# A change to a kernel

A Trainium2 kernel in raw Bass. Each change is traced through the code before it is run; then its result is given, and at the end why.

## The inputs

From the reference program:

~~~python
kernel_name = 'mk_decoder_preln_d1_seqx_r8_4acd30'
~~~

The reference program's inputs, by name, type and shape:

~~~text
x: float32 [32, 56, 256]
ctx_2048: float32 [32, 1500, 256]
mask_BxS2_ik0: int32 [32, 1500]
L0_attn_gamma: float32 [256]
L0_attn_Wq: float32 [256, 2048]
L0_attn_Wkv: float32 [256, 256]
L0_attn_Wo: float32 [2048, 256]
L0_xattn_Wq: float32 [256, 256]
L0_xattn_bq: float32 [256]
L0_xattn_Wk: float32 [256, 256]
L0_xattn_bk: float32 [256]
L0_xattn_Wv: float32 [256, 256]
L0_xattn_bv: float32 [256]
L0_xattn_Wo: float32 [256, 256]
L0_xattn_bo: float32 [256]
L0_xattn_ln_gamma: float32 [256]
L0_xattn_ln_beta: float32 [256]
L0_xattn_residual_scale: float32 []
L0_ffn_gate_w: float32 [1024, 256]
L0_ffn_gate_b: float32 [1024]
L0_ffn_val_w: float32 [1024, 256]
L0_ffn_val_b: float32 [1024]
L0_ffn_out_w: float32 [256, 1024]
L0_ffn_out_b: float32 [256]
~~~

## The kernel

This version passes the check below. Parts that the changes do not touch are left out, as marked.

~~~python
from contextlib import ExitStack
import numpy as np
import concourse.bass as bass
from concourse import mybir
from concourse.alu_op_type import AluOpType as ALU
F32 = mybir.dt.float32
F32R = mybir.dt.float32r
BF16 = mybir.dt.bfloat16
I32 = mybir.dt.int32
ACT = mybir.ActivationFunctionType
X = mybir.AxisListType.X
P = 128
BATCH, S, D = 32, 56, 256
T_CTX = 1500
DC = D // P
ROWS = 2 * S
PAIRS = BATCH // 2
AH, DH = 16, 128
XH, HD = 16, 16
HG, HJ = 4, 4
HR, HE = 4, 2
HID = 4 * D
EPS = 1e-5
GROUP = 4
GROUPS = BATCH // GROUP
GP = GROUP // 2
GR = GROUP * S
AU = AH // 2
# ... lines 29 to 35 stand in the diff
CT = CHUNK // TILE
BC = T_CTX // CHUNK
BT = T_CTX // TILE
PC = 2 * BC
PT = 2 * BT
QW = DC * HE * S
NT = PT // 2
BN = BT // 2
# ... lines 44 to 48 left out
VW = 2 * HD
ROUND = 12582912.0
LIMIT_LO, LIMIT_HI = float(np.exp(-50.0)), float(np.exp(50.0))
# ... lines 52 to 57 left out
    def __init__(self, eng, sem, base=0):
        self.eng, self.sem, self.base, self.n = eng, sem, base, 0
# ... lines 60 to 69 left out
def block_a(nc, dram, keep, early):
    rows, queries, gate_q, val_q, out_q, w_scale = keep
    w_raw = early.raw
    ctx = ExitStack()
    with ctx:
        def sb(name, shape, dt=F32):
# ... lines 76 to 83 stand in the diff
        gamma = sb("gamma", [P, DC])
        cos = sb("cos", [P, S])
# ... lines 86 to 98 left out
        rstd2 = sb("rstd2", [ROWS, PAIRS])
        minus_half = sb("minus_half", [ROWS, PAIRS])
# ... lines 101 to 107 stand in the diff
        keyT = [sb(f"keyT{n}", [P, GROUP, S]) for n in range(2)]
        values = [sb(f"values{n}", [P, GP, DH]) for n in range(2)]
        qT = [sb(f"qT{n}", [P, AU, GROUP, 2, SP]) for n in range(2)]
        masked = sb("masked", [P, AU, 2, S])
        maxima = sb("maxima", [P, AU, 2])
        probs = sb("probs", [P, AU, 2, SP])
        sums = sb("sums", [P, AU, 2])
        probsT = [sb(f"probsT{n}", [P, AU // 2, 2, S]) for n in range(2)]
        outT = sb("outT", [P, AH, ROWS])
        unit_ps = [ctx.enter_context(nc.psum_tensor(f"unit_ps{n}", [P, 512], F32)) for n in range(RING)]
        score_ps = ctx.enter_context(nc.psum_tensor("a_score_ps", [P, 2, 512], F32))
        turn_ps = ctx.enter_context(nc.psum_tensor("turn_ps", [P, AU // 2, P], F32))
        out_ps = ctx.enter_context(nc.psum_tensor("out_ps", [P, 2, 512], F32))
        x_in = [sem(f"x_in{n}") for n in range(2)]
        early_zero = sem("early_zero")
        idle_set = sem("idle_set")
        early_w_in = sem("early_w_in")
        early_in = sem("early_in")
        early_ctx_in = [sem(f"early_ctx_in{n}") for n in range(2)]
# ... lines 127 to 134 left out
        pads_set = sem("pads_set")
# ... lines 136 to 143 left out
        rstd2_ready = sem("rstd2_ready")
        normed2_ready = sem("normed2_ready")
# ... lines 146 to 151 stand in the diff
        rot_ready = sem("rot_ready")
        v_ready = sem("v_ready")
# ... lines 154 to 170 left out
        for p in range(PAIRS):
# ... lines 172 to 177 left out
            if j and g + 2 < GROUPS:
                units += [("norm", g + 2)]
# ... lines 180 to 186 left out
            if j and g + 2 < GROUPS:
                units += [("kv", g + 2)]
# ... lines 189 to 194 stand in the diff
            return unit_free[UNIT[name] % RING]
        block = ctx.enter_context(nc.Block())
        @block.sync
        def _(sp):
            x = dram["x"].rearrange("(n r) d -> r n d", r=ROWS)
            w = dram["attn_Wq"].rearrange("(c p) n -> p c n", p=P)
            sp.dma_start(rows[:, 0:2 * GP, :], x[:, 0:2 * GP, :]).then_inc(x_in[0], 16)
            for to, of in ((ident, dram["c_ident"]), (gamma, dram["attn_gamma"])):
                sp.dma_start(to[:, :], of).then_inc(small_in, 16)
            sp.dma_start(w_kv[:, :, :], dram["attn_Wkv"].rearrange("(c p) n -> p c n", p=P)).then_inc(wkv_in, 16)
            for to, of in ((cos, dram["c_cos"]), (sin, dram["c_sin"]), (causal, dram["c_causal"])):
                sp.dma_start(to[:, :], of).then_inc(small_in, 16)
            for n in range(4):
                sp.dma_start(w_q[:, :, 512 * n:512 * n + 512], w[:, :, 512 * n:512 * n + 512]).then_inc(wq_in[n], 16)
            sp.dma_start(rows[:, 2 * GP:PAIRS, :], x[:, 2 * GP:PAIRS, :]).then_inc(x_in[1], 16)
            sp.dma_start(w_o[:, :, :], dram["attn_Wo"].rearrange("(h p) n -> p h n", p=P)).then_inc(wo_in, 16)
            sp.dma_start(w_xq[:, :, :], dram["xattn_WqT"].rearrange("(c p) n -> p c n", p=P)).then_inc(small2_in, 16)
            sp.dma_start(b_xq[:, :], dram["xattn_bq"]).then_inc(small2_in, 16)
            for n, (src, how, _) in enumerate(W):
                if n:
                    sp.wait_ge(raw_used, n)
                c = src.shape[0] // P
# ... lines 217 to 231 stand in the diff
            nc.gpsimd.memset(early.idle[:, :], 0.0).then_inc(idle_set, 1)
            nc.gpsimd.memset(minus_half[:, :], -0.5).then_inc(ones_set, 1)
            for n in range(2):
                nc.gpsimd.memset(xnT[n][:, :, :, S:SP], 0.0).then_inc(pads_set, 1)
            for n in range(2):
                nc.gpsimd.memset(qT[n][:, :, :, :, S:SP], 0.0).then_inc(pads_set, 1)
# ... lines 238 to 244 stand in the diff
                w = GR if name[0] == "kv" else 2 * GR
                pool.wait_ge(swap_ready, r + 1)
                nc.gpsimd.tensor_tensor(swapped[r % 4][:, 0:w].rearrange("p (n s) -> p n s", s=S),
                                        swapped[r % 4][:, 0:w].rearrange("p (n s) -> p n s", s=S),
                                        sin[:, :].unsqueeze(1).to_broadcast([P, w // S, S]), ALU.mult).then_inc(sin_ready, 1)
# ... lines 250 to 252 left out
                  .then_inc(rstd2_ready, 1)
            def power1(g):
# ... lines 255 to 260 stand in the diff
            power1(1)
            for u in range(AU):
# ... lines 263 to 265 left out
            sines(("kv", 1))
            for p in range(PAIRS):
                g, j = divmod(p, GP)
# ... lines 269 to 274 stand in the diff
                    power(p - 1)
                if p == PAIRS - 1:
                    early.split_low(nc, pool, early_high)
# ... lines 278 to 283 stand in the diff
        @block.vector
        def _(dve):
            chain = Chain(dve, step_a)
            def norm_stats(first, last):
                for p in range(first, last):
                    chain.inc(nc.vector.bn_stats(stats[:, p, :], rows[:, p, :]))
                chain.wait()
                for p in range(first, last):
                    chain.inc(nc.vector.bn_aggr(moments[:, p, :], stats[:, p, :]))
                chain.wait()
                nc.vector.tensor_scalar(var_eps[:, first:last], moments[:, first:last, 1], 1.0 + EPS, EPS * EPS,
                                        ALU.mult, ALU.add).then_inc(var_ready, 1)
            def norm_rows(g):
                dve.wait_ge(rstd_ready, g + 1)
                for k in range(GP):
# ... lines 299 to 304 stand in the diff
                n = w // S
                def by_row(t):
                    return t.rearrange("p (n s) -> p n s", s=S)
                if name[0] == "kv":
# ... lines 309 to 311 left out
                chain.inc(nc.vector.tensor_tensor(by_row(by_cos[r % 2][:, 0:w]), by_row(bank(name)[:, 0:w]),
                                                  cos[:, :].unsqueeze(1).to_broadcast([P, n, S]), ALU.mult))
                chain.wait()
                nc.vector.sem_inc(free(name), 1)
# ... lines 316 to 324 left out
            def less_max(p):
# ... lines 326 to 331 left out
                nc.vector.sem_inc(scores_read, 1)
                chain(nc.vector.tensor_reduce(maxima[:, :, :], masked[:, :, :, :], X, ALU.max))
                nc.vector.tensor_tensor(masked[:, :, :, :], masked[:, :, :, :],
                                        maxima[:, :, :].unsqueeze(3).to_broadcast([P, AU, 2, S]),
                                        ALU.subtract).then_inc(masked_ready, 1)
            def normalise(p):
# ... lines 338 to 340 left out
                nc.vector.tensor_tensor(probs[:, :, :, 0:S], probs[:, :, :, 0:S],
                                        sums[:, :, :].unsqueeze(3).to_broadcast([P, AU, 2, S]),
                                        ALU.mult).then_inc(probs_ready_a, 1)
            def residual(p):
                dve.wait_ge(unit_filled, UNIT[("y", p)] + 1)
                chain(nc.vector.tensor_tensor(rows[:, p, :], bank(("y", p))[0:ROWS, 0:D], rows[:, p, :], ALU.add))
                nc.vector.sem_inc(free(("y", p)), 1)
# ... lines 348 to 350 left out
            def norm2_rows(p):
                dve.wait_ge(rstd2_ready, p + 1)
                nc.vector.tensor_scalar(normed2[:, :], rows[:, p, :], moments2[:, p, 0:1], rstd2[:, p:p + 1],
                                        ALU.subtract, ALU.mult).then_inc(normed2_ready, 1)
            def quantise(n, part):
# ... lines 356 to 359 left out
                elif part == 1:
                    name = ("total", n)
                    dve.wait_ge(unit_filled, UNIT[name] + 1)
                    chain(nc.vector.tensor_scalar(w_scale[:, n:n + 1], bank(name)[:, 0:1], 1.0 / (D * HID), 1e-5,
                                                  ALU.mult, ALU.max))
                    nc.vector.sem_inc(free(name), 1)
                    chain(nc.vector.reciprocal(w_inv[:, n:n + 1], w_scale[:, n:n + 1]))
                    chain.inc(nc.vector.tensor_scalar(w_raw[:, :], w_raw[:, :], w_inv[:, n:n + 1], ROUND, ALU.mult, ALU.add))
                elif part == 2:
# ... lines 369 to 371 left out
                      .then_inc(raw_used, 1)
            dve.wait_ge(x_in[0], 16)
# ... lines 374 to 380 stand in the diff
            norm_rows(1)
            for u in range(1, half):
# ... lines 383 to 385 left out
            for u in range(half, AU):
                rotary(("q", 0, u))
            rotary(("kv", 1))
            for p in range(PAIRS):
                g, j = divmod(p, GP)
                more = [("q", g + 1, AU // 2 * j + k) for k in range(AU // 2)] if g + 1 < GROUPS else []
                less_max(p)
                for name in more[0:1]:
                    rotary(name)
# ... lines 395 to 400 stand in the diff
                    norm_stats(GP * (g + 3), GP * (g + 4))
                for n in range(3):
# ... lines 403 to 412 left out
                if j and g + 2 < GROUPS:
                    rotary(("kv", g + 2))
                if p == PAIRS - 1:
                    early.set_up(nc, dve, chain, early_w_high, early_in)
# ... lines 417 to 419 left out
        def _(act):
            def normed_out(g):
# ... lines 422 to 432 stand in the diff
                act.wait_ge(unit_filled, UNIT[name] + 1)
                if r >= 4:
                    act.wait_ge(rot_ready, r - 3)
                nc.scalar.copy(swapped[r % 4][0:64, 0:w], bank(name)[64:128, 0:w])
                ins = nc.scalar.copy(swapped[r % 4][64:128, 0:w], bank(name)[0:64, 0:w])
                ins.then_inc(swap_ready, 1)
                if name[0] == "kv":
                    g = name[1]
                    nc.scalar.copy(values[g % 2][:, :, :].rearrange("p k n -> p (k n)"), bank(name)[:, D:2 * D])\
                      .then_inc(v_ready, 1)
            def exps(p):
                act.wait_ge(masked_ready, p + 1)
                nc.scalar.activation(probs[:, :, :, 0:S], masked[:, :, :, :], ACT.Exp, scale=DH ** -0.5).then_inc(exp_ready, 1)
# ... lines 446 to 454 left out
            def normed2_out(p):
                name = ("norm2", p)
                act.wait_ge(unit_filled, UNIT[name] + 1)
                nc.scalar.copy(xn2T[:, :, :].rearrange("p c s -> p (c s)"), bank(name)[:, 0:DC * ROWS]).then_inc(xn2T_ready, 1)
                act.wait_ge(xn2T_ready, p + 1)
                nc.scalar.sem_inc(free(name), 1)
            def queries_out(p):
                name = ("xq", p)
                act.wait_ge(unit_filled, UNIT[name] + 1)
                for n in range(DC):
                    nc.scalar.activation(queries[:, n, p * ROWS:(p + 1) * ROWS], bank(name)[:, n * ROWS:(n + 1) * ROWS],
                                         ACT.Identity, bias=b_xq[:, n:n + 1]).then_inc(xq_ready, 1)
                act.wait_ge(xq_ready, DC * (p + 1))
# ... lines 468 to 475 stand in the diff
                if u == half:
                    normed_out(1)
                swap(("q", 0, u))
            swap(("kv", 1))
            act.wait_ge(small2_in, 16 * SMALL2)
            for p in range(PAIRS):
                g, j = divmod(p, GP)
                more = [("q", g + 1, AU // 2 * j + k) for k in range(AU // 2)] if g + 1 < GROUPS else []
# ... lines 484 to 488 left out
                if p == PAIRS - 1:
                    early.split_high(nc, act, early_w_in, early_w_high, early_ctx_in[0], early_high)
                for name in more[1:2]:
# ... lines 492 to 497 stand in the diff
                out_half(p, 0, 0)
# ... lines 499 to 506 left out
                if j and g + 2 < GROUPS:
                    swap(("kv", g + 2))
# ... lines 509 to 512 left out
        def _(pe):
            def begin(name):
                n = UNIT[name]
# ... lines 516 to 518 left out
            def norm_turn(g):
                to = begin(("norm", g))
                pe.wait_ge(normed_ready, GP * (g + 1))
                for c in range(DC):
                    for k in range(GP):
                        at = c * GR + k * ROWS
                        ins = nc.tensor.transpose(to[:, at:at + ROWS], normed[g % 2][:, k, c * P:(c + 1) * P],
                                                  ident[0:ROWS, 0:ROWS])
# ... lines 527 to 552 stand in the diff
                pe.wait_ge(rot_ready, ROT[("kv", g)] + 1)
                if p:
                    pe.wait_ge(scores_read, p)
                for u in range(AU):
                    pe.wait_ge(rot_ready, ROT[("q", g, u)] + 1)
                    for b in range(2):
                        for h in range(2):
                            ins = nc.tensor.matmul(score_ps[SP * h:SP * h + SP, b, u * S:(u + 1) * S],
                                                   qT[g % 2][:, u, 2 * j + b, h, :], keyT[g % 2][:, 2 * j + b, :],
                                                   start=True, stop=True, skip_group_check=True)
# ... lines 563 to 583 left out
            def out_rows(p):
                to = begin(("y", p))
# ... lines 586 to 590 left out
                ins.then_inc(unit_filled, 1)
            def norm2_turn(p):
                to = begin(("norm2", p))
# ... lines 594 to 597 left out
                ins.then_inc(unit_filled, 1)
            def cross_q(p):
                to = begin(("xq", p))
# ... lines 601 to 606 left out
                ins.then_inc(unit_filled, 1)
            def total(n):
                to = begin(("total", n))
                pe.wait_ge(ones_set, 2)
                pe.wait_ge(w_sums, n + 1)
                nc.tensor.matmul(to[:, 0:1], ones[:, :], w_sum[:, n:n + 1], start=True, stop=True).then_inc(unit_filled, 1)
            def spare(bank, n):
                keep_clock(nc, early.idle, bank, n)
# ... lines 615 to 617 left out
            spare(turn_bank, 20)
            pe.wait_ge(small_in, 16 * SMALL)
# ... lines 620 to 626 stand in the diff
                    norm_turn(1)
                if u % 2 == 0:
# ... lines 629 to 631 left out
            for p in range(PAIRS):
                g, j = divmod(p, GP)
                more = [AU // 2 * j + k for k in range(AU // 2)] if g + 1 < GROUPS else []
# ... lines 635 to 678 left out
def context_chunk(dram, x):
    c = x % BC
    return dram["ctxT"][x // BC].rearrange("(k p) t -> p k t", p=P)[:, :, c * CHUNK:(c + 1) * CHUNK]
def keep_clock(nc, idle, bank, n):
    for _ in range(n):
        nc.tensor.matmul(bank, idle[:, 0:P], idle[:, :], start=True, stop=True)
class Early:
    def __init__(self, sb):
        self.raw = sb("raw_early", [P, DC * HID])
# ... lines 688 to 729 stand in the diff
        for k in range(2):
            nc.scalar.copy(self.w_h[:, k, :, :], self.w_f[:, k, :, :]).then_inc(w_high, 1)
        act.wait_ge(ctx_in, 16)
        for k in range(DC):
            nc.scalar.copy(self.high[:, k, :], self.ring(0)[:, k, :]).then_inc(high_ready, 1)
    def split_low(self, nc, pool, high_ready):
        for k in range(DC):
            pool.wait_ge(high_ready, k + 1)
            nc.gpsimd.tensor_tensor(self.low[:, k, :], self.ring(0)[:, k, :], self.high[:, k, :].bitcast(F32), ALU.subtract)
    def spread_queries(self, nc, pool, queries):
        for n in range(2):
            for k in range(DC):
                nc.gpsimd.tensor_tensor(
                    self.spread[n][:, k, :, :],
                    queries[:, k, n * S:(n + 1) * S].unsqueeze(1).to_broadcast([P, HE, S]),
                    self.head_of[:, :].unsqueeze(2).to_broadcast([P, HE, S]), ALU.mult)
    def set_up(self, nc, dve, chain, w_high, loaded):
        dve.wait_ge(w_high, 2)
        for k in range(2):
# ... lines 749 to 755 stand in the diff
def block_b(nc, dram, out, keep, early):
    rows, queries, gate_q, val_q, out_q, w_scale = keep
    ctx = ExitStack()
    with ctx:
        def sb(name, shape, dt=F32):
            return ctx.enter_context(nc.sbuf_tensor(name, shape, dt))
        def sem(name):
            return ctx.enter_context(nc.semaphore(name))
        raw = [early.ring(0), early.ring(1), sb("raw2", [P, DC, CHUNK])]
# ... lines 765 to 773 stand in the diff
        sums = sb("sums_b", [P, 2, HG // 2, S])
        totals = sb("totals", [P, 2, HG // 2, S])
        heads = sb("heads", [P, HG // 2, 2, S])
        delta = sb("delta", [ROWS, D])
        x3 = sb("x3", [ROWS, D])
        x3_bias = sb("x3_bias", [ROWS, D])
        z3 = sb("z3", [ROWS, D])
# ... lines 781 to 789 left out
        xq = sb("xq", [ROWS, D], BF16)
        xqT = sb("xqT", [P, DC, ROWS], BF16)
        gate = sb("gate", [ROWS, HID])
        sig = sb("sig", [ROWS, HID])
        hidden = sb("hidden", [ROWS, HID])
        hq = sb("hq", [ROWS, HID], BF16)
        hqT = sb("hqT", [P, HID // P, ROWS], BF16)
        y_out = sb("y_out", [ROWS, D])
        score_ps = ctx.enter_context(nc.psum_tensor("score_ps", [P, HR, 512], F32))
        proj_ps = [ctx.enter_context(nc.psum_tensor(f"proj_ps{n}", [P, 512], F32)) for n in range(2)]
# ... lines 800 to 805 stand in the diff
        piece_ready = sem("piece_ready")
        keys_ready = sem("keys_ready")
# ... lines 808 to 832 left out
        def wait_chunk(eng, ring, load_n):
            loads = load_n - 1 if ring < 2 else load_n
            if loads:
                eng.wait_ge(ctx_in[ring], 16 * loads)
# ... lines 837 to 839 left out
        @block.sync
        def _(sp):
# ... lines 842 to 847 stand in the diff
            def body(i, first, last):
                for c in range(PC):
                    if last and c >= 3:
                        break
                    if PC * i + c:
                        sp.wait_ge(low_ready, DC * (PC * i + c))
                    load(c % 3, 2 * i + 1 + c // BC, c)
                if not first:
# ... lines 856 to 861 left out
            sp.wait_ge(out_stored, 16 * PAIRS)
        @block.gpsimd
        def _(pool):
# ... lines 865 to 868 left out
            def split_low(x, ring, load_n, r):
                for k in range(DC):
                    pool.wait_ge(high_ready, DC * (x - 1) + k + 1)
                    wait_chunk(pool, ring, load_n)
                    nc.gpsimd.tensor_tensor(low[r][:, k, :], raw[ring][:, k, :], high[r][:, k, :].bitcast(F32),
                                            ALU.subtract).then_inc(low_ready, 1)
            def spread_queries(n, r):
                for k in range(DC):
                    nc.gpsimd.tensor_tensor(
                        spread[r][:, k, :, :],
# ... lines 879 to 884 stand in the diff
                nc.gpsimd.tensor_tensor(x3_bias[:, :], x3[:, :], out_b[:, :], ALU.add).then_inc(bias_ready, 1)
            def power(n):
                pool.wait_ge(var_ready, n + 1)
                nc.gpsimd.tensor_tensor(rstd[:, :], var_eps[:, :], minus_half[:, :], ALU.pow).then_inc(rstd_ready, 1)
            def body(i, first, last):
                for c in range(PC):
                    if not (last and c >= PC - 2):
                        pool.wait_ge(piece_ready, 4 * (PC * i + c + 1))
                        split_low(PC * i + c + 2, (c + 2) % 3, 2 * i + (c + 2) // 3 + 1, c % 2)
                    if c == 0 and not first:
# ... lines 895 to 914 left out
        def _(act):
            def split_high(ring, load_n, r, k):
                wait_chunk(act, ring, load_n)
                nc.scalar.copy(high[r][:, k, :], raw[ring][:, k, :]).then_inc(high_ready, 1)
            def keys_out(x, p, r):
                act.wait_ge(piece_ready, 4 * x + p + 1)
                nc.scalar.activation(keys[r][:, p, :], proj_ps[p][:, 0:CHUNK], ACT.Identity,
                                     bias=b_k[:, p:p + 1]).then_inc(keys_ready, 1)
# ... lines 923 to 957 left out
        def _(dve):
# ... lines 959 to 963 left out
            def limit(i, t, half):
                dve.wait_ge(exps_ready, NT * i + t + 1)
                tile = exps[t % 2][:, half, :, :].rearrange("p r n -> p (r n)")
                n, at = 2 * i + t // BN, 2 * (t % BN) + half
                nc.vector.tensor_scalar(tile, tile, LIMIT_LO, top[:, n, at:at + 1], ALU.max, ALU.min)\
                  .then_inc(probs_ready, 1)
            def read_sums(i, k):
# ... lines 971 to 979 left out
                nc.vector.sem_inc(sums_read, 1)
# ... lines 981 to 993 left out
            def tail_steps(p, first):
# ... lines 995 to 1000 left out
                def project():
                    side(p, 0)
                    nc.vector.scalar_tensor_tensor(delta[:, :], side_ps[0:ROWS, 0:D], res[:, 0:1], b_xo[:, :],
                                                   ALU.mult, ALU.add).then_inc(side_read, 1)
                    dve.wait_ge(side_read, SIDES * p + 1)
                    moments_of(delta[:, :])
                def add_delta():
# ... lines 1008 to 1011 left out
                    nc.vector.scalar_tensor_tensor(x3[:, :], delta[:, :], rstd[:, 0:1], rows[:, p, :],
                                                   ALU.mult, ALU.add).then_inc(x3_ready, 1)
# ... lines 1014 to 1040 left out
                def gates(k):
# ... lines 1042 to 1047 left out
                    nc.vector.sem_inc(side_read, 1)
                def values_(k):
# ... lines 1050 to 1054 left out
                    nc.vector.sem_inc(side_read, 1)
# ... lines 1056 to 1060 left out
                def hidden_turned():
                    side(p, 6)
                    nc.vector.tensor_copy(hqT[:, :, :].rearrange("p c n -> p (c n)"),
                                          side_ps[:, 0:HID // P * ROWS // 2].bitcast(BF16)).then_inc(side_read, 1)
                def finish():
# ... lines 1066 to 1070 left out
                    nc.vector.scalar_tensor_tensor(y_out[:, :], side_ps[0:ROWS, 0:D], dequant[:, 2:3], x3_bias[:, :],
                                                   ALU.mult, ALU.add).then_inc(out_ready, 1)
                    dve.wait_ge(out_ready, p + 1)
                    nc.vector.sem_inc(side_read, 1)
# ... lines 1075 to 1080 left out
            def body(i, first, last):
                tail = {} if first else tail_steps(i - 1, False)
                for t in range(NT):
# ... lines 1084 to 1095 left out
                    if last and t == BN + 3:
                        divide(i, 0)
                    for q in range(2) if half == 1 and not (last and c == PC - 1) else ():
# ... lines 1099 to 1103 left out
                if not first:
                    tail[NT]()
# ... lines 1106 to 1111 stand in the diff
            for half in range(2):
                limit(LAST, NT - 1, half)
# ... lines 1114 to 1118 left out
        def _(pe):
            def piece(x, p, r, cold=False):
# ... lines 1121 to 1126 left out
                if p < 2:
                    terms = [(w_h, high), (w_h, low), (w_l, high)]
# ... lines 1129 to 1133 left out
                else:
                    terms = [(high, w_h), (high, w_l), (low, w_h)]
                    for q in range(2):
                        at = (2 * (p - 2) + q) * TILE
# ... lines 1138 to 1143 left out
            def scores(i, t, warm):
                c, at = t // 2, 2 * (t % 2)
# ... lines 1146 to 1151 left out
                for half in range(2):
                    for k in range(DC):
                        for r in range(HR):
                            to = half * QW + k * HE * S
# ... lines 1156 to 1161 left out
            def value_and_ones(r, tile, head):
                at = (tile * XH + head) * VW - (HD if head // HJ % 2 else 0)
                return vals[r][:, :, :, :].rearrange("p t h v -> p (t h v)")[:, at:at + VW]
            def add_up(i, t, warm):
                c, at = t // 2, 2 * (t % 2)
# ... lines 1167 to 1225 left out
            def body(i, first, last):
                tail = {} if first else tail_steps(i - 1)
                for t in range(NT):
# ... lines 1229 to 1237 left out
                    if last and c == PC - 1:
                        pe.wait_ge(vals_ready, 2 * PC * PAIRS)
                        spare(3)
                    if t == NT - 1 and not first:
                        tail[NT]()
                    if t:
                        add_up(i, t - 1, not first or t - 1 >= BN)
                    elif not first:
                        add_up(i - 1, NT - 1, True)
            for p in range(4):
# ... lines 1248 to 1253 stand in the diff
            spare(6)
            add_up(LAST, NT - 1, True)
# ... lines 1256 to 1267 left out
def build(nc, dram, out):
    ctx = ExitStack()
    with ctx:
        def sb(name, shape, dt=F32):
            return ctx.enter_context(nc.sbuf_tensor(name, shape, dt))
        keep = (sb("rows", [ROWS, PAIRS, D]), sb("queries", [P, DC, BATCH * S]), sb("gate_q", [P, DC, HID], BF16),
                sb("val_q", [P, DC, HID], BF16), sb("out_q", [P, HID // P, D], BF16), sb("w_scale", [P, 3]))
        early = Early(sb)
# ... lines 1276 to 1292 left out
def kernel(x, ctx_2048, mask_BxS2_ik0, L0_attn_gamma, L0_attn_Wq, L0_attn_Wkv, L0_attn_Wo, L0_xattn_Wq, L0_xattn_bq,
# ... lines 1294 to 1315 left out
    dram = {name: nc.dram_tensor(f"in_{name}", v.shape, mybir.dt.from_np(v.dtype), kind="ExternalInput").ap()
# ... lines 1317 to 1321 left out
~~~

## The check

Each version is built for the chip and then run in the instruction-level simulator with its race detector on. The run must end, and the outputs must be finite and agree with the reference within bounds. A version can fail by a data race, a semaphore race, a deadlock, NaN or inf, wrong values, a read of memory that it has not written, or a refusal by the build. The simulator fills memory that was never written with NaN and refuses most reads of bytes that still belong to an earlier tile.

## Change 1, to the kernel above

~~~diff
--- before.py
+++ after.py
@@ -29,7 +29,8 @@
 SP = 64
 RING = 3
 TOTALS = (2, 6, 10)
-N_EARLY = 14
+N_EARLY = 8
+N_LATE = 6
 WEIGHTS_AT = 13
 TILE = 125
 CHUNK = 500
@@ -76,8 +77,15 @@
             return ctx.enter_context(nc.sbuf_tensor(name, shape, dt))
         def sem(name):
             return ctx.enter_context(nc.semaphore(name))
-        w_q = sb("w_q", [P, DC, AH * DH])
-        w_kv = sb("w_kv", [P, DC, 2 * DH])
+        def plain_and_low(name, shape):
+            with nc.sbuf_tensor(name, shape, F32) as plain:
+                pass
+            return plain, sb(name + "_l", shape, F32R)
+        w_q, w_ql = plain_and_low("w_q", [P, DC, AH * DH])
+        w_qh = sb("w_qh", [P, DC, AH * DH], F32R)
+        w_kv, w_kvl = plain_and_low("w_kv", [P, DC, 2 * DH])
+        w_kvh = sb("w_kvh", [P, DC, 2 * DH], F32R)
+        early.share(w_q[:, :, :].rearrange("p c n -> p (c n)"))
         w_o = sb("w_o", [P, AH, D])
         w_xq = sb("w_xq", [P, DC, D])
         b_xq = sb("b_xq", [P, DC])
@@ -101,7 +109,8 @@
         table = sb("table", [P, 1])
         normed = [sb(f"normed{n}", [ROWS, GP, D]) for n in range(2)]
         normed2 = sb("normed2", [ROWS, D])
-        xnT = [sb(f"xnT{n}", [P, DC, GROUP, SP]) for n in range(2)]
+        xnT_h = [sb(f"xnT_h{n}", [P, DC, GROUP, SP], F32R) for n in range(2)]
+        xnT, xnT_l = zip(*[plain_and_low(f"xnT{n}", [P, DC, GROUP, SP]) for n in range(2)])
         xn2T = sb("xn2T", [P, DC, ROWS])
         swapped = [sb(f"swapped{n}", [P, 2 * GR]) for n in range(4)]
         by_cos = [sb(f"by_cos{n}", [P, 2 * GR]) for n in range(2)]
@@ -146,6 +155,9 @@
         unit_filled = sem("unit_filled")
         unit_free = [sem(f"unit_free{n}") for n in range(RING)]
         xnT_ready = sem("xnT_ready")
+        xnT_l_ready = sem("xnT_l_ready")
+        wq_high = sem("wq_high")
+        wq_low = sem("wq_low")
         xn2T_ready = sem("xn2T_ready")
         swap_ready = sem("swap_ready")
         sin_ready = sem("sin_ready")
@@ -189,6 +201,14 @@
         units += [("xq", PAIRS - 2), ("y", PAIRS - 1), ("norm2", PAIRS - 1), ("xq", PAIRS - 1)]
         UNIT = {name: n for n, name in enumerate(units)}
         ROT = {name: n for n, name in enumerate([name for name in units if name[0] in ("kv", "q")])}
+        LOWS = {1: ((0, 3), (3, 3)), 2: ((3, 5), (5, 7)), 3: ((7, 9), (9, 9))}
+        HIGHS = {1: (0, 5), 2: (5, 9)}
+        no_pad = early.idle[:, 0:DC * GROUP * (SP - S)].rearrange("p (c b s) -> p c b s", c=DC, b=GROUP)
+        def lows(g):
+            return DC * (g - 1) + min(g - 1, 2)
+        def weight_part(n):
+            at = slice(2 * DH * (n - 1), 2 * DH * n)
+            return tuple(w[:, :, at] for w in (w_q, w_qh, w_ql)) if n else tuple(w[:, :, :] for w in (w_kv, w_kvh, w_kvl))
         def bank(name):
             return unit_ps[UNIT[name] % RING]
         def free(name):
@@ -217,15 +237,16 @@
                 sp.dma_start(w_raw[:, :].rearrange("p (c n) -> p c n", c=c), src.rearrange(how, p=P))\
                   .then_inc(raw_in[n], 16)
                 if n == 0:
-                    for k, name in enumerate(("xattn_WkT", "xattn_WvT")):
-                        sp.dma_start(early.w_f[:, k, :, :], dram[name].rearrange("(c p) n -> p c n", p=P))\
-                          .then_inc(early_w_in, 16)
-                    sp.wait_ge(early_zero, 2)
+                    sp.wait_ge(early_zero, 1)
                     for to, of in early.loads(dram):
                         sp.dma_start(to, of).then_inc(early_in, 16)
             sp.wait_ge(raw_used, 3)
-            for c in range(2):
-                sp.dma_start(early.ring(c), context_chunk(dram, c)).then_inc(early_ctx_in[c], 16)
+            sp.dma_start(early.ring(0), context_chunk(dram, 0)).then_inc(early_ctx_in[0], 16)
+            sp.wait_ge(unit_filled, UNIT[("q", GROUPS - 1, AU - 1)] + 1)
+            for k, name in enumerate(("xattn_WkT", "xattn_WvT")):
+                sp.dma_start(early.w_f[:, k, :, :], dram[name].rearrange("(c p) n -> p c n", p=P)).then_inc(early_w_in, 16)
+            sp.dma_start(early.mask_i, dram["mask"]).then_inc(early_in, 16)
+            sp.dma_start(early.ring(1), context_chunk(dram, 1)).then_inc(early_ctx_in[1], 16)
             sp.wait_ge(early_ctx_in[1], 16)
         @block.gpsimd
         def _(pool):
@@ -238,7 +259,6 @@
             nc.gpsimd.memset(probs[:, :, :, S:SP], 0.0).then_inc(pads_set, 1)
             nc.gpsimd.memset(ones[:, :], 1.0).then_inc(ones_set, 1)
             nc.gpsimd.memset(early.b_v[:, :], 0.0).then_inc(early_zero, 1)
-            nc.gpsimd.memset(early.w_xo[:, :, :], 0.0).then_inc(early_zero, 1)
             pool.wait_ge(ones_set, 2)
             def sines(name):
                 r = ROT[name]
@@ -255,6 +275,12 @@
                 at = slice(GP * g, GP * g + GP)
                 pool.wait_ge(var_ready, g + 1)
                 nc.gpsimd.tensor_tensor(rstd[:, at], var_eps[:, at], minus_half[:, at], ALU.pow).then_inc(rstd_ready, 1)
+            def weights_low(first, last):
+                for n in range(first, last):
+                    w, h, low = weight_part(n)
+                    pool.wait_ge(unit_filled, UNIT[("q", 1, n - 1) if n else ("kv", 1)] + 1)
+                    pool.wait_ge(wq_high, n + 1)
+                    nc.gpsimd.tensor_tensor(low, w, h.bitcast(F32), ALU.subtract).then_inc(wq_low, 1)
             power1(0)
             pool.wait_ge(small_in, 16 * SMALL)
             sines(("kv", 0))
@@ -269,6 +295,8 @@
                 more = [("q", g + 1, AU // 2 * j + k) for k in range(AU // 2)] if g + 1 < GROUPS else []
                 for name in more[0:2]:
                     sines(name)
+                if p in LOWS:
+                    weights_low(*LOWS[p][0])
                 if j and g + 3 < GROUPS:
                     power1(g + 3)
                 if p:
@@ -278,6 +306,8 @@
                     early.spread_queries(nc, pool, queries)
                 for name in more[2:4]:
                     sines(name)
+                if p in LOWS:
+                    weights_low(*LOWS[p][1])
                 if j and g + 2 < GROUPS:
                     sines(("kv", g + 2))
             power(PAIRS - 1)
@@ -299,6 +329,18 @@
                     p = GP * g + k
                     nc.vector.tensor_scalar(normed[g % 2][:, k, :], rows[:, p, :], moments[:, p, 0:1], rstd[:, p:p + 1],
                                             ALU.subtract, ALU.mult).then_inc(normed_ready, 1)
+            def normed_low(g):
+                name = ("norm", g)
+                dve.wait_ge(xnT_ready, DC * (g + 1))
+                if g < 4:
+                    nc.vector.tensor_copy(xnT_l[g % 2][:, :, :, S:SP], no_pad).then_inc(xnT_l_ready, 1)
+                for c in range(DC):
+                    nc.vector.scalar_tensor_tensor(xnT_l[g % 2][:, c, :, 0:S],
+                                                   bank(name)[:, c * GR:(c + 1) * GR].rearrange("p (b s) -> p b s", s=S),
+                                                   gamma[:, c:c + 1], xnT_h[g % 2][:, c, :, 0:S].bitcast(F32),
+                                                   ALU.mult, ALU.subtract).then_inc(xnT_l_ready, 1)
+                dve.wait_ge(xnT_l_ready, lows(g))
+                nc.vector.sem_inc(free(name), 1)
             def rotary(name):
                 r, g = ROT[name], name[1]
                 w = GR if name[0] == "kv" else 2 * GR
@@ -374,7 +416,7 @@
             norm_stats(0, GP)
             norm_rows(0)
             dve.wait_ge(small_in, 16 * SMALL)
-            dve.wait_ge(pads_set, 5)
+            dve.wait_ge(pads_set, 7)
             rotary(("kv", 0))
             norm_stats(GP, 2 * GP)
             rotary(("q", 0, 0))
@@ -395,6 +437,8 @@
                 normalise(p)
                 for name in more[1:2]:
                     rotary(name)
+                if j and g + 2 < GROUPS:
+                    normed_low(g + 2)
                 if j == 0 and g + 2 < GROUPS:
                     norm_rows(g + 2)
                 if j and g + 3 < GROUPS:
@@ -422,11 +466,16 @@
                 name = ("norm", g)
                 act.wait_ge(unit_filled, UNIT[name] + 1)
                 for c in range(DC):
-                    nc.scalar.activation(xnT[g % 2][:, c, :, 0:S],
+                    nc.scalar.activation((xnT_h if g >= 2 else xnT)[g % 2][:, c, :, 0:S],
                                          bank(name)[:, c * GR:(c + 1) * GR].rearrange("p (b s) -> p b s", s=S),
                                          ACT.Copy, scale=gamma[:, c:c + 1]).then_inc(xnT_ready, 1)
-                act.wait_ge(xnT_ready, DC * (g + 1))
-                nc.scalar.sem_inc(free(name), 1)
+                if g < 2:
+                    act.wait_ge(xnT_ready, DC * (g + 1))
+                    nc.scalar.sem_inc(free(name), 1)
+            def weights_high(first, last):
+                for n in range(first, last):
+                    w, h, _ = weight_part(n)
+                    nc.scalar.copy(h, w).then_inc(wq_high, 1)
             def swap(name):
                 r = ROT[name]
                 w = GR if name[0] == "kv" else 2 * GR
@@ -468,8 +517,10 @@
                 nc.scalar.sem_inc(free(name), 1)
             act.wait_ge(idle_set, 1)
             nc.scalar.copy(table[:, :], early.idle[:, 0:1])
+            for pads in xnT_h:
+                nc.scalar.copy(pads[:, :, :, S:SP], no_pad).then_inc(pads_set, 1)
             act.wait_ge(small_in, 16 * SMALL)
-            act.wait_ge(pads_set, 5)
+            act.wait_ge(pads_set, 7)
             normed_out(0)
             swap(("kv", 0))
             for u in range(AU):
@@ -492,6 +543,8 @@
                     swap(name)
                 if j and g + 2 < GROUPS:
                     normed_out(g + 2)
+                if p in HIGHS:
+                    weights_high(*HIGHS[p])
                 probs_out(p, 0)
                 for name in more[2:3]:
                     swap(name)
@@ -527,26 +580,43 @@
                 ins.then_inc(unit_filled, 1)
             def keys_values(g):
                 to = begin(("kv", g))
+                x, x_h, x_l = (t[g % 2][:, :, :, :] for t in (xnT, xnT_h, xnT_l))
                 pe.wait_ge(xnT_ready, DC * (g + 1))
-                for c in range(DC):
-                    nc.tensor.matmul(to[:, 0:GR].rearrange("p (b s) -> p b s", s=S), w_kv[:, c, 0:DH],
-                                     xnT[g % 2][:, c, :, 0:S], start=(c == 0), stop=(c == DC - 1))
+                if g < 2:
+                    terms = [(w_kv, x)]
+                else:
+                    pe.wait_ge(wq_low, 1)
+                    pe.wait_ge(xnT_l_ready, lows(g))
+                    terms = [(w_kvh, x_h), (w_kvh, x_l), (w_kvl, x_h)]
+                end = (len(terms) - 1, DC - 1)
+                for n, (w, xn) in enumerate(terms):
+                    for c in range(DC):
+                        nc.tensor.matmul(to[:, 0:GR].rearrange("p (b s) -> p b s", s=S), w[:, c, 0:DH],
+                                         xn[:, c, :, 0:S], start=(n == 0 and c == 0), stop=((n, c) == end))
                 for k in range(GP):
-                    for c in range(DC):
-                        for b in range(2):
-                            ins = nc.tensor.matmul(to[SP * b:SP * b + SP, D + k * DH:D + (k + 1) * DH],
-                                                   xnT[g % 2][:, c, 2 * k + b, :], w_kv[:, c, DH:2 * DH],
-                                                   start=(c == 0), stop=(c == DC - 1), skip_group_check=True)
+                    for n, (w, xn) in enumerate(terms):
+                        for c in range(DC):
+                            ins = nc.tensor.matmul(to[:, D + k * DH:D + (k + 1) * DH],
+                                                   xn[:, c, 2 * k:2 * k + 2, :].rearrange("p b s -> p (b s)"),
+                                                   w[:, c, DH:2 * DH], start=(n == 0 and c == 0), stop=((n, c) == end),
+                                                   skip_group_check=True)
                 ins.then_inc(unit_filled, 1)
             def heads_q(g, u):
                 to = begin(("q", g, u))
+                x, x_h, x_l = (t[g % 2][:, :, :, :] for t in (xnT, xnT_h, xnT_l))
                 pe.wait_ge(xnT_ready, DC * (g + 1))
+                if g < 2:
+                    terms = [(w_q, x)]
+                else:
+                    pe.wait_ge(wq_low, u + 2)
+                    terms = [(w_qh, x_h), (w_qh, x_l), (w_ql, x_h)]
                 for h in range(2):
-                    for c in range(DC):
-                        at = (2 * u + h) * DH
-                        ins = nc.tensor.matmul(to[:, h * GR:(h + 1) * GR].rearrange("p (b s) -> p b s", s=S),
-                                               w_q[:, c, at:at + DH], xnT[g % 2][:, c, :, 0:S],
-                                               start=(c == 0), stop=(c == DC - 1))
+                    at = (2 * u + h) * DH
+                    for n, (w, xn) in enumerate(terms):
+                        for c in range(DC):
+                            ins = nc.tensor.matmul(to[:, h * GR:(h + 1) * GR].rearrange("p (b s) -> p b s", s=S),
+                                                   w[:, c, at:at + DH], xn[:, c, :, 0:S],
+                                                   start=(n == 0 and c == 0), stop=(n == len(terms) - 1 and c == DC - 1))
                 ins.then_inc(unit_filled, 1)
             def scores(p):
                 g, j = divmod(p, GP)
@@ -620,7 +690,7 @@
             norm_turn(0)
             spare(turn_bank, 5)
             pe.wait_ge(wkv_in, 16)
-            pe.wait_ge(pads_set, 5)
+            pe.wait_ge(pads_set, 7)
             keys_values(0)
             for u in range(AU):
                 if u == half:
@@ -688,42 +758,31 @@
         self.idle = sb("idle", [P, 512], BF16)
         self.w_h = sb("w_h", [P, 2, DC, D], F32R)
         self.w_l = sb("w_l", [P, 2, DC, D], F32R)
-        self.w_f = sb("w_f", [P, 2, DC, D])
         self.high = sb("high_early", [P, DC, CHUNK], F32R)
         self.low = sb("low_early", [P, DC, CHUNK], F32R)
         self.spread = [sb(f"spread{n}", [P, DC, HE, S]) for n in range(2)]
         self.b_k = sb("b_k", [P, DC])
         self.head_of = sb("head_of", [P, HE])
-        self.mask_i = sb("mask_i", [TILE, BATCH, BT], I32)
         self.top = sb("top", [TILE, BATCH, BT])
         self.ident_h = sb("ident_h", [P, P], BF16)
         self.b_v = sb("b_v", [P, HG // 2])
-        self.w_xo = sb("w_xo", [P, HG // 2, D])
         self.part = sb("part", [P, 2])
         self.b_xo = sb("b_xo", [ROWS, D])
         self.res = sb("res", [ROWS, 1])
-        self.ln_gamma = sb("ln_gamma", [ROWS, D])
-        self.ln_beta = sb("ln_beta", [ROWS, D])
-        self.gate_b = sb("gate_b", [ROWS, HID])
-        self.val_b = sb("val_b", [ROWS, HID])
-        self.out_b = sb("out_b", [ROWS, D])
+    def share(self, room):
+        n = 2 * DC * D
+        self.w_f = room[:, 0:n].rearrange("p (k c n) -> p k c n", k=2, c=DC)
+        self.mask_i = room[0:TILE, n:n + BATCH * BT].bitcast(I32).rearrange("p (b t) -> p b t", b=BATCH)
     def ring(self, n):
         return self.raw[:, n * DC * CHUNK:(n + 1) * DC * CHUNK].rearrange("p (k t) -> p k t", k=DC)
     def loads(self, dram):
-        pairs = [(self.mask_i[:, :, :], dram["mask"]),
-                 (self.b_k[:, :], dram["xattn_bk"]),
+        pairs = [(self.b_k[:, :], dram["xattn_bk"]),
                  (self.head_of[:, :], dram["c_head_of"]),
                  (self.ident_h[:, :], dram["c_ident_h"]),
                  (self.b_xo[:, :], dram["xattn_bo"].partition_broadcast(ROWS)),
                  (self.res[:, :], dram["xattn_rs"].partition_broadcast(ROWS)),
-                 (self.ln_gamma[:, :], dram["xattn_gamma"].partition_broadcast(ROWS)),
-                 (self.ln_beta[:, :], dram["xattn_beta"].partition_broadcast(ROWS)),
-                 (self.gate_b[:, :], dram["ffn_gate_b"].partition_broadcast(ROWS)),
-                 (self.val_b[:, :], dram["ffn_val_b"].partition_broadcast(ROWS)),
-                 (self.out_b[:, :], dram["ffn_out_b"].partition_broadcast(ROWS))]
-        pairs += [(self.b_v[:, :], dram["xattn_bv"]), (self.part[:, :], dram["c_part"]),
-                  (self.w_xo[:, :, :], dram["xattn_WoT"].rearrange("(a p) n -> p a n", p=P))]
-        assert len(pairs) == N_EARLY
+                 (self.b_v[:, :], dram["xattn_bv"]), (self.part[:, :], dram["c_part"])]
+        assert len(pairs) == N_EARLY - 1
         return pairs
     def split_high(self, nc, act, w_in, w_high, ctx_in, high_ready):
         act.wait_ge(w_in, 32)
@@ -749,7 +808,7 @@
             nc.vector.tensor_tensor(self.w_l[:, k, :, :], self.w_f[:, k, :, :],
                                     self.w_h[:, k, :, :].bitcast(F32), ALU.subtract)
         dve.wait_ge(loaded, 16 * N_EARLY)
-        chain(nc.vector.tensor_scalar(self.top[:, :, :], self.mask_i[:, :, :], 0.5, LIMIT_HI, ALU.is_gt, ALU.mult))
+        chain(nc.vector.tensor_scalar(self.top[:, :, :], self.mask_i, 0.5, LIMIT_HI, ALU.is_gt, ALU.mult))
         chain.inc(nc.vector.tensor_scalar(self.top[:, :, :], self.top[:, :, :], LIMIT_LO, None, ALU.add))
         chain(nc.vector.tensor_scalar(self.res[:, :], self.res[:, :], 0.0, 0.3, ALU.max, ALU.min))
         chain.inc(nc.vector.tensor_scalar(self.b_xo[:, :], self.b_xo[:, :], self.res[:, 0:1], None, ALU.mult))
@@ -765,9 +824,13 @@
         high = [early.high, sb("high1", [P, DC, CHUNK], F32R)]
         low = [early.low, sb("low1", [P, DC, CHUNK], F32R)]
         w_h, w_l, b_k, spread, top = early.w_h, early.w_l, early.b_k, early.spread, early.top
-        head_of, ident_h, b_v, w_xo, b_xo, res, part = (early.head_of, early.ident_h, early.b_v, early.w_xo,
-                                                              early.b_xo, early.res, early.part)
-        ln_gamma, ln_beta, gate_b, val_b, out_b = early.ln_gamma, early.ln_beta, early.gate_b, early.val_b, early.out_b
+        head_of, ident_h, b_v, b_xo, res, part = early.head_of, early.ident_h, early.b_v, early.b_xo, early.res, early.part
+        w_xo = sb("w_xo", [P, HG // 2, D])
+        ln_gamma = sb("ln_gamma", [ROWS, D])
+        ln_beta = sb("ln_beta", [ROWS, D])
+        gate_b = sb("gate_b", [ROWS, HID])
+        val_b = sb("val_b", [ROWS, HID])
+        out_b = sb("out_b", [ROWS, D])
         keys = [sb(f"keys{n}", [P, DC, CHUNK]) for n in range(2)]
         vals = [sb(f"vals{n}", [TILE, CT, XH, VW]) for n in range(2)]
         exps = [sb(f"exps{n}", [TILE, 2, HR, QW]) for n in range(2)]
@@ -800,6 +863,7 @@
         sum_ps = ctx.enter_context(nc.psum_tensor("sum_ps", [P, HG, S], F32))
         side_ps = ctx.enter_context(nc.psum_tensor("side_ps", [P, 512], F32))
         ctx_in = [sem(f"ctx_in{n}") for n in range(3)]
+        late_in = sem("late_in")
         setup_p = sem("setup_p")
         high_ready = sem("high_ready")
         low_ready = sem("low_ready")
@@ -842,6 +906,15 @@
             def load(n, b, c):
                 sp.dma_start(raw[n][:, :, :], context_chunk(dram, BC * b + c % BC)).then_inc(ctx_in[n], 16)
             load(2, 0, 2)
+            late = ((w_xo[:, :, :], dram["xattn_WoT"].rearrange("(a p) n -> p a n", p=P)),
+                    (ln_gamma[:, :], dram["xattn_gamma"].partition_broadcast(ROWS)),
+                    (ln_beta[:, :], dram["xattn_beta"].partition_broadcast(ROWS)),
+                    (gate_b[:, :], dram["ffn_gate_b"].partition_broadcast(ROWS)),
+                    (val_b[:, :], dram["ffn_val_b"].partition_broadcast(ROWS)),
+                    (out_b[:, :], dram["ffn_out_b"].partition_broadcast(ROWS)))
+            assert len(late) == N_LATE
+            for to, of in late:
+                sp.dma_start(to, of).then_inc(late_in, 16)
             def store(p):
                 sp.wait_ge(out_ready, p + 1)
                 sp.dma_start(out[p * ROWS:(p + 1) * ROWS, :], y_out[:, :]).then_inc(out_stored, 16)
@@ -879,6 +952,8 @@
                         queries[:, k, n * S:(n + 1) * S].unsqueeze(1).to_broadcast([P, HE, S]),
                         head_of[:, :].unsqueeze(2).to_broadcast([P, HE, S]), ALU.mult).then_inc(spread_ready, 1)
             def add_beta(p):
+                if p == 0:
+                    pool.wait_ge(late_in, 16 * N_LATE)
                 nc.gpsimd.tensor_tensor(rows[:, p, :], rows[:, p, :], ln_beta[:, :], ALU.add).then_inc(rows_ready, 1)
             def add_bias(p):
                 pool.wait_ge(x3_ready, p + 1)
@@ -1106,6 +1181,7 @@
             for q in range(2):
                 values_copy(0, q, 0)
             body(0, True, False)
+            dve.wait_ge(late_in, 16 * N_LATE)
             for i in range(1, LAST):
                 body(i, False, False)
             body(LAST, False, True)
@@ -1248,6 +1324,7 @@
                 piece(0, p, 0, cold=True)
             pe.wait_ge(setup_p, 3)
             body(0, True, False)
+            pe.wait_ge(late_in, 16 * N_LATE)
             for i in range(1, LAST):
                 body(i, False, False)
             body(LAST, False, True)
~~~

### Trace

1. Hunks in order.
- Constants: `N_EARLY` 14→8, `N_LATE = 6`.
- `plain_and_low` puts `w_ql`, `w_kvl` and `xnT_l` at the freed address of the plain tensors. New: `w_qh`, `w_kvh`, `xnT_h`, and `early.share`.
- Semaphores `xnT_l_ready`, `wq_high`, `wq_low`; helpers `LOWS`, `HIGHS`, `no_pad`, `lows`, `weight_part`.
- SP: `w_f`, mask and ring 1 load after the last q unit.
- Pool: one memset fewer, `weights_low` added.
- DVE: `normed_low`, pads wait 7.
- ACT: groups ≥ 2 write `xnT_h`; `weights_high`; two pad copies.
- PE: three-term products, a 128-column V product, pads wait 7.
- Early/block B: six constants move to B under `late_in`, awaited by Pool, DVE and PE.

2. Does block A still fit? Growth: `w_qh` 16384 + `w_kvh` 2048 + `xnT_h` 4096 = 22528. Removed: `w_f` 4096, mask 1536, `w_xo` 2048, gammas and betas 2048, `gate_b`/`val_b` 8192, `out_b` 1024 = 18944. Net +3584 bytes.
   - Keep: 16384+14336+12288+12 = 43020.
   - Early: 8192+1024+8192+8000+1792+16+1536+256+16+1028 = 30052.
   - Block A, large: w_q, w_qh, w_o 49152; w_kv, w_kvh, w_xq 6144; normed and normed2 5120; xnT pairs 8192; xn2T 896; swapped 7168; by_cos 3584; keyT and values 3840; qT 32768; masked to sums 7808; probsT 3584; outT 7168 = 135424.
   - Small tensors are partly in omitted lines; visible uses suggest about 3084 bytes.
   
   The sum is about 211580 against about 208 KiB (224 KiB less the 16 KiB scratch, as the Trainium skill's SBUF page gives). Padding small tensors to 32 bytes adds about 260. It fits, by about 1,000 bytes, with part of the sum inferred.

3. Can `w_ql` overwrite `w_q` too early? Part n covers columns 256(n-1) to 256n, exactly `heads_q(g, n-1)`. Pool waits for `UNIT[("q", 1, n - 1)] + 1`, so groups 0 and 1 have read those columns, and for `wq_high` ≥ n+1, so ACT has read them. For n = 0 it waits for kv 1. The subtraction is in place with equal patterns. The two waits close it.
   ACT's reads of `w_q` follow its waits on every q(0,u) unit, which PE filled after the weight loads.

4. Is there a cycle through `wq_low`? Trip p=1: Pool does q(1,4), q(1,5) sines, then n = 0..2; ACT `HIGHS[1]` makes 5 after `normed_out(2)`. kv 2 needs 1. Trip p=2: q(2,0), q(2,1) need 2 and 3, present; n = 3,4 follow, then q(2,2), q(2,3) need 4 and 5; then n = 5,6, with ACT making 9. Trip p=3: q(2,4), q(2,5) need 6 and 7, present; n = 7,8 give 9 before q(2,6), q(2,7) need 8 and 9. Each need is met by an earlier Pool step. ACT reaches `weights_high` after swaps of `more[0]` and `more[1]`, whose sines precede `weights_low`. Some act/unit lines are omitted; the printed order shows no cycle.

5. Does moving the norm-bank release to DVE hang the three-bank ring? DVE runs `normed_low(g+2)` after `rotary(more[1])`, matching ACT's `normed_out` after the `more[1:2]` swap. It waits for `xnT_ready` = DC(g+1), so ACT finished with the bank and the two engines do not collide there. The increment comes after `xnT_l_ready` reaches `lows(g)`: g=2 gives 3 (one pad copy, two lows), g=3 gives 6, g=4 gives 8, g=7 gives 14. The counts agree.

6. Are `xnT_l` and `xnT_h` overwritten under a reader? `normed_low(2)` at p=1 writes over `xnT[0]`, last read by q(0,7), which DVE has rotated. `normed_low(3)` at p=3 writes over `xnT[1]`, last read by q(1,7) at p=1. Group 4 writes at p=5, after q(2,7) at p=3. ACT's rewrite of `xnT_h[0]` follows its swap of q(2,7), filled after PE waited for DVE's lows, so DVE's reads are ordered as well.

7. Who writes the pads? `xnT_h` pads: ACT from zeroed `early.idle` after `idle_set`; 2·4·8 = 64 elements match the target. `xnT_l` pads: DVE for g = 2, 3 only, and later groups write only 0:S. `pads_set` is 2+2+1+2 = 7, and ACT increments before it waits.

8. Are the new operands legal? Terms pair F32R with F32R and F32 with F32. V output columns are 256..511, 128 partitions, one bank; stationary is 2×64 contiguous. `start` falls only on the first of six products, and each V column group ends before the next opens. PSUM page: a start clears bits over the bank but not data, so the finished key columns survive. The DVE `scalar_tensor_tensor` has one PSUM input. These places are sound, and high plus low products keep the precision.

9. Does `share` clobber live weights? `w_f` takes words 0..1023 and the mask 1024..1407 of 4096. SP waits for q(7,7), last reader of `w_ql`. `early_in` gets 7+1 = 8 increments of 16, as `set_up` awaits; `w_f` keeps its 32. ACT and DVE consume at p=15. Ring 0 still loads after `raw_used` 3; ring 1 is awaited by SP before the block ends.

10. Are late constants read early? DVE and PE wait for 96 before body 1, and the tails exist only when `first` is false. Pool waits in `add_beta(0)`; `add_bias` needs `x3_ready`, which DVE makes later. The `w_xo` load covers the whole tensor, so the dropped memset leaves no hole. `b_v` still waits for its single memset through `early_zero` 1. The omitted ACT tail hangs on data from DVE and PE.

11. Forecast: no failing access appears. The riskiest new access is Pool's in-place write of `w_ql` over `w_q`, closed by the waits on `UNIT[("q", 1, n - 1)] + 1` and `wq_high`. The remaining doubt is the narrow space margin and the omitted unit order. A pass is expected.

Verdict before the run: it passes the check (chance of passing: 80 in 100).

### Result

The version passed the check.

## Why change 1 passed

A near version read memory that it had not written, or went out of bounds:

~~~text
RuntimeError: Attempt to read data for sbuf tensor xnT0 (id: 60) accessed memory that's potentially conflicting with
  - xnT0_l (line 77, 
~~~

From that version to this one:

~~~diff
--- before.py
+++ after.py
@@ -204,4 +204,7 @@
         LOWS = {1: ((0, 3), (3, 3)), 2: ((3, 5), (5, 7)), 3: ((7, 9), (9, 9))}
         HIGHS = {1: (0, 5), 2: (5, 9)}
+        no_pad = early.idle[:, 0:DC * GROUP * (SP - S)].rearrange("p (c b s) -> p c b s", c=DC, b=GROUP)
+        def lows(g):
+            return DC * (g - 1) + min(g - 1, 2)
         def weight_part(n):
             at = slice(2 * DH * (n - 1), 2 * DH * n)
@@ -250,4 +253,6 @@
             nc.gpsimd.memset(early.idle[:, :], 0.0).then_inc(idle_set, 1)
             nc.gpsimd.memset(minus_half[:, :], -0.5).then_inc(ones_set, 1)
+            for n in range(2):
+                nc.gpsimd.memset(xnT[n][:, :, :, S:SP], 0.0).then_inc(pads_set, 1)
             for n in range(2):
                 nc.gpsimd.memset(qT[n][:, :, :, :, S:SP], 0.0).then_inc(pads_set, 1)
@@ -328,4 +333,6 @@
                 name = ("norm", g)
                 dve.wait_ge(xnT_ready, DC * (g + 1))
+                if g < 4:
+                    nc.vector.tensor_copy(xnT_l[g % 2][:, :, :, S:SP], no_pad).then_inc(xnT_l_ready, 1)
                 for c in range(DC):
                     nc.vector.scalar_tensor_tensor(xnT_l[g % 2][:, c, :, 0:S],
@@ -333,5 +340,5 @@
                                                    gamma[:, c:c + 1], xnT_h[g % 2][:, c, :, 0:S].bitcast(F32),
                                                    ALU.mult, ALU.subtract).then_inc(xnT_l_ready, 1)
-                dve.wait_ge(xnT_l_ready, DC * (g - 1))
+                dve.wait_ge(xnT_l_ready, lows(g))
                 nc.vector.sem_inc(free(name), 1)
             def rotary(name):
@@ -511,7 +518,6 @@
             act.wait_ge(idle_set, 1)
             nc.scalar.copy(table[:, :], early.idle[:, 0:1])
-            zeros = early.idle[:, 0:DC * GROUP * (SP - S)].rearrange("p (c b s) -> p c b s", c=DC, b=GROUP)
-            for pads in (*xnT_h, *xnT_l):
-                nc.scalar.copy(pads[:, :, :, S:SP], zeros).then_inc(pads_set, 1)
+            for pads in xnT_h:
+                nc.scalar.copy(pads[:, :, :, S:SP], no_pad).then_inc(pads_set, 1)
             act.wait_ge(small_in, 16 * SMALL)
             act.wait_ge(pads_set, 7)
@@ -581,5 +587,5 @@
                 else:
                     pe.wait_ge(wq_low, 1)
-                    pe.wait_ge(xnT_l_ready, DC * (g - 1))
+                    pe.wait_ge(xnT_l_ready, lows(g))
                     terms = [(w_kvh, x_h), (w_kvh, x_l), (w_kvl, x_h)]
                 end = (len(terms) - 1, DC - 1)
~~~

The weakest place is the pad columns S:SP of `xnT`, whose bytes `plain_and_low` shares between `xnT0` and `xnT0_l`. For g < 2 the value product reads all of them under the plain name: `xn[:, c, 2 * k:2 * k + 2, :]`.

In the near version ACT's start-up loop, `for pads in (*xnT_h, *xnT_l)`, zeroed them as `xnT_l`, and nothing wrote them as `xnT`. The message has a read of `xnT0` conflicting with `xnT0_l`. The reader is cut off, and is likely that matmul. The rule comes from the message and the check: in most reads, bytes must be read under the tensor that last wrote them.

This version lets Pool write `xnT[n][:, :, :, S:SP]` first, which PE awaits through `pads_set` 7. The low pads come only in `normed_low`, under `if g < 4`. It runs at g = 2 and 3, after DVE has rotated q(0,7) and q(1,7), the last units to read the plain tensors. The extra increments are counted in `lows(g)`: 3, 6, 8 and on to 14 at g = 7, the same in DVE and PE.

The near writer stored zeros, so the values would likely match on a chip; not run.

The trace in hindsight. Step 11 names Pool's in-place write of `w_ql` over `w_q`, closed in step 3, as the riskiest access; the near failure was elsewhere, in the ground of steps 5, 6 and 7: `lows(g)`, the reuse of `xnT[0]` and `xnT[1]`, and the pad writers. Recounted: net growth 3584 bytes, sum 211580, `pads_set` 7, `lows` 3, 6, 8, 14, mask words 1024 to 1407, `late_in` 96.

Step 7 is thin at the real risk. It counts Pool's two plain pad memsets inside 2+2+1+2, but does not name them as what lets PE read the pads as `xnT`. Step 6 supplies the order for the overwrite.

Step 2 rests partly on a guess for small tensors (3084 and about 260 bytes), steps 4 and 10 on left-out lines. The pass settles that the build found room, and in the simulator that no cycle appeared.

To carry over. Where two named tensors share bytes, check every region read under each name, pads included, for a write under that same name first, and for the second name's write coming after the first name's last read of the data it overwrites.
